# A change to a kernel

A Trainium2 kernel in raw Bass. Each change is traced through the code before it is run; then its result is given, and at the end why.

## The inputs

From the reference program:

~~~python
kernel_name = 'mk_decoder_preln_d1_seqx_r8_c6dde1'
~~~

The reference program's inputs, by name, type and shape:

~~~text
x: float32 [32, 64, 256]
ctx_1024: float32 [32, 64, 128]
fside_BxSx2_0: float32 [32, 64, 2]
L0_attn_Wq: float32 [256, 2048]
L0_attn_bq: float32 [2048]
L0_attn_Wk: float32 [256, 128]
L0_attn_bk: float32 [128]
L0_attn_Wv: float32 [256, 128]
L0_attn_bv: float32 [128]
L0_attn_Wo: float32 [2048, 256]
L0_attn_bo: float32 [256]
L0_xattn_Wq: float32 [256, 256]
L0_xattn_Wkv: float32 [128, 512]
L0_xattn_Wout: float32 [256, 256]
L0_xattn_bout: float32 [256]
L0_ffn_gate_w: float32 [16, 256]
L0_ffn_expert_up_w: float32 [16, 352, 256]
L0_ffn_expert_down_w: float32 [16, 256, 176]
L0_ffn_shared_up_w: float32 [704, 256]
L0_ffn_shared_down_w: float32 [256, 352]
~~~

## The kernel

This version passes the check below. Parts that the changes do not touch are left out, as marked.

~~~python
from contextlib import ExitStack
import concourse.bass as bass
from concourse import mybir
ALU = mybir.AluOpType
ACT = mybir.ActivationFunctionType
AX = mybir.AxisListType
F32 = mybir.dt.float32
BF16 = mybir.dt.bfloat16
I32 = mybir.dt.int32
U32 = mybir.dt.uint32
P = 128
D = 256
C2 = D // P
SEQ = 64
TOK = 2048
T = TOK // P
HEADS, HD = 32, 8
CTX = 128
E, TOPK, GROUPS, TOPG = 16, 4, 4, 2
INTER = 176
HALF_I = INTER // 2
SI = 352
SC = (SI + P - 1) // P
SIP = SC * P
# ... lines 25 to 30 stand in the diff
ACC = TOK + P
EPS = 1e-5
XSCALE = float(HD) ** -0.5
ASCALE = 1.0 / 128.0
TWO_PI_HI = 6.28125
TWO_PI_LO = 6.283185307179586 - 6.28125
ROUND = 1.5 * 2.0 ** 23
PI_IN = 3.1415925
AHEAD = 3
def decoder_kernel(nc, x, ctxT, pos, wk, wv, bk, bv, wo, bo, xwq, xwk, xwv, xwout, xbout, gate, upw, downw,
                   supw, sdownw, identity, identity_b, head_mask, inject_rows, before, rope_freq, region_base, iota_e,
                   token_ids, pad_rows, tile_ids, ones_f, ones_b, out):
    with ExitStack() as ctx:
# ... lines 44 to 49 left out
        scores = ctx.enter_context(nc.psum_tensor("scores", [P, 2048], F32))
        B4, B5, B6, B7 = (ctx.enter_context(nc.psum_tensor(f"bank{k}", [P, 512], F32)) for k in range(4, 8))
        SB = [scores[:, 512 * k:512 * k + 512] for k in range(4)]
# ... lines 53 to 80 left out
        sup_s = sb("sup_s", [P, C2, 2, SIP])
        sdown_s = sb("sdown_s", [P, SC, D])
        xres = sb("xres", [P, T, D])
        xn3T_all = sb("xn3T_all", [P, T, D])
        cosT = sb("cosT", [P, TOK])
        sinT = sb("sinT", [P, TOK])
        prob = sb("prob", [P, 2048])
# ... lines 88 to 116 left out
        kblk = sb("kblk", [P, 2, 2, 8, SEQ])
# ... lines 118 to 157 left out
        tail_i = sb("tail_i", [1, E], I32)
        cpad = sb("cpad", [P, E])
        cfl = sb("cfl", [P, E])
        cgt = sb("cgt", [P, E])
        nt = sb("nt", [P, E])
        tend = sb("tend", [P, E])
        past = sb("past", [P, E])
# ... lines 165 to 172 stand in the diff
        sil = xn1[:, 0:INTER]
        act_ = xn2[:, 0:INTER]
        aT = xn2T[0:HALF_I, :].rearrange("p (c q) -> p c q", c=2)
        spare = {(eng.engine, k): eng.alloc_register(f"spare{k}") for eng in (nc.vector, nc.gpsimd, nc.tensor) for k in range(3)}
# ... lines 177 to 195 stand in the diff
            return buf[:, bass.ds(t, 1), :].rearrange("p a d -> p (a d)")
        def hold(eng, count, k=0):
            if isinstance(count, int):
                return count
            eng.reg_add(spare[eng.engine, k], count, 0)
            return spare[eng.engine, k]
        def past_wait(eng):
            eng.wait_ge(S["zero_set"], 5)
        def fin_part(k, q):
            place = ((cosT[:], sinT[:]), (prob[:], probT[:].rearrange("p c q -> p (c q)")))[k // 2][q]
# ... lines 206 to 211 stand in the diff
            for n in range(AHEAD + 1):
                body(n, lambda k, n=n: k <= n)
            with eng.Fori(AHEAD + 1, T - 1) as n:
                body(n, lambda k: True)
            for n in range(T - 1, T + AHEAD):
                body(n, lambda k, n=n: n - k < T)
        posb = xn3T_all[:, 0:8, :].rearrange("p t d -> p (t d)")
        angle = xn3T_all[:, 8:16, :].rearrange("p t d -> p (t d)")
        LN = [{what: f"{what}{k}" for what in ("bn", "agg", "lnv", "rs0", "nt", "rstd")} for k in range(3)]
        @block.sync
        def _(sp):
            sp.dma_start(ident[:], identity).then_inc(S["ident_in"], 16)
            sp.dma_start(tile_of(xres, 0), x[0:P, :]).then_inc(S["x0_in"], 16)
            sp.dma_start(wk_s[:], wk.rearrange("(c p) n -> p c n", p=P)).then_inc(S["w1_in"], 16)
            sp.dma_start(wv_s[:], wv.rearrange("(c p) n -> p c n", p=P)).then_inc(S["w1_in"], 16)
            sp.dma_start(bk_s[:], bk.rearrange("(p a) -> p a", a=1)).then_inc(S["w1_in"], 16)
            sp.dma_start(bv_s[:], bv.rearrange("(p a) -> p a", a=1)).then_inc(S["w1_in"], 16)
            sp.dma_start(bo_s[:], bo.partition_broadcast(P)).then_inc(S["w1_in"], 16)
            sp.dma_start(prob[:].rearrange("p (h n) -> p h n", n=D),
                          wo.rearrange("(h d) n -> d h n", d=P)[:, 0:8, :]).then_inc(S["wo_in"], 16)
            sp.dma_start(probT[:].rearrange("p c q -> p (c q)").rearrange("p (h n) -> p h n", n=D),
                          wo.rearrange("(h d) n -> d h n", d=P)[:, 8:16, :]).then_inc(S["wo_in"], 16)
# ... lines 234 to 297 left out
        def _(pool):
# ... lines 299 to 311 left out
            pool.tensor_tensor(wob, wob, wob2, op=ALU.add).then_inc(S["wosum_step"], 1)
            for k, w in enumerate((1024, 512)):
                pool.wait_ge(S["wosum_step"], k + 1)
                pool.tensor_tensor(wob[:, 0:w], wob[:, 0:w], wob[:, w:2 * w], op=ALU.add).then_inc(S["wosum_step"], 1)
            pool.wait_ge(S["wosum_step"], 3)
            pool.tensor_tensor(wosum[:], wob[:, 0:D], wob[:, D:2 * D], op=ALU.add).then_inc(S["wosum_done"], 1)
# ... lines 318 to 324 left out
                pool.tensor_tensor(xbo[:], tile_of(xres, t), bo_s[:], op=ALU.add).then_inc(S["xbo_done"], 1)
# ... lines 326 to 330 left out
                    pool.tensor_copy(tile_of(xn3T_all, d), xn3T[:]).then_inc(S["xn3T_kept"], 1)
# ... lines 332 to 336 left out
                    pool.tensor_copy(xrow[:, 0:D], xn3[:]).then_inc(S["row_done"], 1)
                    pool.tensor_copy(xrow[:, D:D + 1].bitcast(I32), tokid[:, bass.ds(d, 1)]).then_inc(S["tok_done"], 1)
                if live(0):
                    pool.wait_ge(S["ks_done"], n + 1)
                    pool.tensor_tensor(kT[:], kr[:], ks[:], op=ALU.add).then_inc(S["kT_done"], 1)
# ... lines 342 to 363 left out
                    pool.tensor_tensor(xbout1[:], tile_of(xres, b), xbout_s[:], op=ALU.add).then_inc(S["xbout_done"], 1)
            loop1(pool, step)
            pool.wait_ge(S["acc_zeroed"], 32 * (ACC // P))
            def add(t, k, seen):
# ... lines 368 to 375 left out
            for k in range(RING):
                add(k, k, None if k < 2 else 16 * (k // 2))
            with pool.Fori(1, RT // RING) as g:
                for k in range(RING):
                    add(g * RING + k, k, g * 16 * (RING // 2) + 16 * (k // 2))
        @block.scalar
        def _(act):
            act.dma_start(freq[:], rope_freq).then_inc(S["pos_in"], 16)
            act.dma_start(posb, pos).then_inc(S["pos_in"], 16)
            act.preload_act_table_set("natural_log_exp_and_others")
            def rsqrt(k, t):
# ... lines 387 to 390 left out
                act.activation(rs[:], lnv[:], ACT.Exp, scale=-0.5).then_inc(S[LN[k]["rs0"]], 1)
            def next_xn1T(t):
                act.wait_ge(S["xn1Tp_done"], t + 1)
                act.activation(xn1T[:], B4[:, 0:D], ACT.Copy).then_inc(S["xn1T_ev"], 1)
            def next_qkv(t):
                act.wait_ge(S["qkv1_done"], t + 1)
                act.activation(kT1[:], B4[:, 0:P], ACT.Identity, bias=bk_s[:]).then_inc(S["kT1_ev"], 1)
                act.activation(vT1[:], B4[:, P:2 * P], ACT.Identity, bias=bv_s[:]).then_inc(S["vT1_ev"], 1)
                act.activation(v1[:], B4[:, 2 * P:3 * P], ACT.Copy).then_inc(S["v1_ev"], 1)
# ... lines 400 to 406 stand in the diff
            act.activation(cosT[:], posb, ACT.Sin, scale=-1.0, bias=1.5707963267948966).then_inc(S["cos_done"], 1)
            act.preload_act_table_set("natural_log_exp_and_others")
            def probabilities(t, h):
                act.wait_ge(S["inj_done"], 2 * t + 1 + h)
                if h == 0 and not first(t):
                    act.wait_ge(S["tp_done"], 4 * t)
                act.activation(prob[:, 1024 * h:1024 * h + 1024], scores[:, 1024 * h:1024 * h + 1024],
                               ACT.Exp, scale=XSCALE).then_inc(S["prob_done"], 1)
            def quarter(t, q, bank):
# ... lines 416 to 421 stand in the diff
                    probabilities(c, 1)
                    quarter(c, 1, B7)
                if live(0):
                    for h, name in ((0, "p1a"), (1, "p1b")):
                        r = slice(SEQ * h, SEQ * h + SEQ)
                        if h == 0:
                            act.wait_ge(S["nmx1_done"], a + 1)
                            if not first(a):
                                act.wait_ge(S["p1n_done"], a)
                        act.activation(p1[r, r], B5[r, r], ACT.Exp, bias=nmx1[r, :], scale=ASCALE,
                                       accum_out=sum1[r, :]).then_inc(S[name], 1)
                if live(3):
                    act.wait_ge(S["lsh_done"], d + 1)
                    act.activation(lex[:], lsh[:], ACT.Exp, accum_out=lsum[:]).then_inc(S["lex_done"], 1)
                if more(n):
                    rsqrt(0, n + 1)
                if live(2):
                    quarter(c, 3, B7)
                if live(1):
                    act.wait_ge(S["xn2Tp_done"], b + 1)
                    act.activation(xn2T[:], B6[:, 0:D], ACT.Copy).then_inc(S["xn2T_ev"], 1)
                if live(0):
                    act.wait_ge(S["p1Tp_done"], a + 1)
# ... lines 445 to 453 stand in the diff
                    rsqrt(2, c)
                if more(n):
                    next_xn1T(n + 1)
                if live(1):
                    act.wait_ge(S["v_done"], b + 1)
                    if first(b):
                        act.wait_ge(S["vblk_set"], 3)
                    for hp in range(2):
                        r = slice(64 * hp, 64 * hp + 64)
                        act.activation(vblk[r, :, :, hp, 0:8],
                                       B5[r, :].rearrange("p (b c h d) -> p b c h d", b=2, h=2, d=HD)[:, :, :, hp, :],
                                       ACT.Copy).then_inc(S["vblk_ev"], 1)
                if live(1):
                    act.wait_ge(S["mTp_done"], b + 1)
                    act.activation(mT[:], B6[:, 0:64].bitcast(BF16), ACT.Copy).then_inc(S["mT_ev"], 1)
                if more(n):
# ... lines 470 to 485 stand in the diff
            def routed_tile(t, k, more):
                act.wait_ge(S["up_done"], t + 1)
                act.activation(sil, SB[0][:, 0:INTER], ACT.Silu).then_inc(S["sil_done"], 1)
                if more:
                    transposed(k, t + 2)
                act.wait_ge(S["aTp_done"], t + 1)
                act.activation(aT.rearrange("p c q -> p (c q)"), SB[2][0:HALF_I, 0:2 * P], ACT.Copy).then_inc(S["aT_ev"], 1)
# ... lines 493 to 495 left out
            with act.Fori(1, RT // RING - 1) as g:
# ... lines 497 to 501 left out
        def _(dve):
# ... lines 503 to 518 left out
            def ln_step3(k, t):
                _, _, rs, ntm, rstd = ln[k]
                dve.wait_ge(S[LN[k]["nt"]], 2 * t + 2)
                dve.tensor_scalar(rstd[:], ntm[:, 1:2], 1.5, rs[:], ALU.add, ALU.mult).then_inc(S[LN[k]["rstd"]], 1)
            def ln_step4(k, t, dst, name):
                mv, _, _, _, rstd = ln[k]
                dve.wait_ge(S[LN[k]["rstd"]], t + 1)
                dve.tensor_scalar(dst[:], tile_of(xres, t), mv[:, 0:1], rstd[:], ALU.subtract, ALU.mult).then_inc(S[name], 1)
            dve.wait_ge(S["zero_set"], 5)
            dve.wait_ge(S["x0_in"], 16)
# ... lines 529 to 532 left out
            ln_step4(0, 0, xn1, "xn1_done")
            dve.wait_ge(S["pos_in"], 32)
            st_n = [0]
            def turn(ins):
                ins.then_inc(S["angle_step"], 1)
                st_n[0] += 1
                dve.wait_ge(S["angle_step"], st_n[0])
            turn(dve.tensor_scalar(angle, posb, freq[:, 0:1], None, ALU.mult))
            turn(dve.tensor_scalar(cosT[:], angle, 1.0 / 6.283185307179586, ROUND, ALU.mult, ALU.add))
# ... lines 542 to 548 stand in the diff
                dve.wait_ge(S["tp_done"], 4 * t + q + 1)
                dve.tensor_copy(probT[:, 4 * q:4 * q + 4, :].rearrange("p c q -> p (c q)"), B4[:]).then_inc(S["tpD_ev"], 1)
            R = 13
            def after(d, k):
                dve.wait_ge(S["r_step"], d * R + k)
            def after_for_max(d, k):
                held = hold(dve, d * R + k)
                past_wait(dve)
                dve.wait_ge(S["r_step"], held)
            def best_groups(d, t, with_ln):
                dve.wait_ge(S["lex_done"], d + 1)
                dve.reciprocal(lrs[:], lsum[:]).then_inc(S["r_step"], 1)
# ... lines 561 to 563 left out
                dve.tensor_scalar(prb[:], lex[:], lrs[:], None, ALU.mult).then_inc(S["r_step"], 1)
# ... lines 565 to 567 left out
                dve.reduce_max(gmax[:, 0:GROUPS], prb[:].rearrange("p (g e) -> p g e", g=GROUPS), AX.X).then_inc(S["r_step"], 1)
# ... lines 569 to 577 left out
                dve.tensor_copy(gidf[:], gidx[:, 0:TOPG]).then_inc(S["r_step"], 1)
# ... lines 579 to 582 left out
                dve.tensor_tensor(gm[:], ghot[:, 0, :], ghot[:, 1, :], op=ALU.add).then_inc(S["r_step"], 1)
# ... lines 584 to 586 left out
            def weigh_experts(d, c, with_ln):
                dve.wait_ge(S["eidx_done"], d + 1)
                dve.tensor_copy(eidf[:], eidx[:, 0:TOPK]).then_inc(S["eidf_done"], 1)
# ... lines 590 to 592 left out
                dve.tensor_scalar(wsum1[:], wsum[:], 1e-20, None, ALU.add).then_inc(S["r_step"], 1)
# ... lines 594 to 599 left out
                dve.tensor_reduce(self32[:], ehot[:].rearrange("p k e -> p e k"), AX.X, ALU.add).then_inc(S["r_step"], 1)
                dve.reciprocal(wrec[:], wsum1[:]).then_inc(S["wrec_done"], 1)
# ... lines 602 to 604 left out
                dve.tensor_copy(sel[:], self32[:]).then_inc(S["sel_done"], 1)
                dve.tensor_tensor(msel[:], msc[:], self32[:], op=ALU.mult).then_inc(S["msel_done"], 1)
                if with_ln:
                    if not first(c):
                        dve.wait_ge(S["row_done"], c)
                    ln_step4(2, c, xn3, "xn3_done")
                dve.wait_ge(S["wrec_done"], d + 1)
                dve.wait_ge(S["msel_done"], d + 1)
                if not first(d):
                    dve.wait_ge(S["scattered"], d * 16 * TOPK)
                dve.tensor_scalar(xrow[:, D + 1:ROW], msel[:], wrec[:], None, ALU.mult).then_inc(S["cw_done"], 1)
            def slots_products(d):
                dve.wait_ge(S["slotE_done"], d + 1)
                dve.tensor_tensor(slot4[:], ehot[:], slotE[:, None, :].to_broadcast([P, TOPK, E]), op=ALU.mult) \
                    .then_inc(S["slot4_done"], 1)
            def slots_sums(d):
                dve.wait_ge(S["slot4_done"], d + 1)
                dve.reduce_sum(slotf[:], slot4[:], AX.X).then_inc(S["slotf_done"], 1)
# ... lines 623 to 628 stand in the diff
                    quarter(c, 0)
                if live(0):
                    dve.wait_ge(S["s1_done"], a + 1)
                    for h in range(2):
                        r = slice(SEQ * h, SEQ * h + SEQ)
                        dve.reduce_max(mx1[r, :], B5[r, r], AX.X).then_inc(S["mx1_done"], 1)
                if live(4):
                    slots_products(n - 4)
                if live(0):
                    dve.wait_ge(S["mx1_done"], 2 * a + 2)
                    dve.tensor_scalar(nmx1[:], mx1[:], -ASCALE, None, ALU.mult).then_inc(S["nmx1_done"], 1)
                if live(3):
                    dve.wait_ge(S["gate_done"], d + 1)
                    dve.reduce_max(lmx[:], B6[:, 0:E], AX.X).then_inc(S["lmx_done"], 1)
                if live(4):
                    slots_sums(n - 4)
                if live(3):
                    dve.wait_ge(S["lmx_done"], d + 1)
                    dve.tensor_scalar(lsh[:], B6[:, 0:E], lmx[:], None, ALU.subtract).then_inc(S["lsh_done"], 1)
# ... lines 648 to 651 left out
                if more(n):
                    dve.bn_stats(st[:], tile_of(xres, n + 1)).then_inc(S["bn0"], 1)
                if more(n):
                    ln_aggregate(0, n + 1)
                if live(0):
                    dve.wait_ge(S["p1a"], a + 1)
                    dve.wait_ge(S["p1b"], a + 1)
                    dve.reciprocal(rsum1[:], sum1[:]).then_inc(S["rsum1_done"], 1)
                    dve.wait_ge(S["rsum1_done"], a + 1)
                    dve.tensor_scalar(p1n[:], p1[:], rsum1[:], None, ALU.mult).then_inc(S["p1n_done"], 1)
                if live(3):
                    best_groups(d, n + 1, more(n))
                elif more(n):
                    ln_step1(0, n + 1)
                    ln_step2(0, n + 1)
                    ln_step3(0, n + 1)
                    ln_step4(0, n + 1, xn1, "xn1_done")
                if live(1):
                    dve.wait_ge(S["q_done"], b + 1)
# ... lines 671 to 676 stand in the diff
                    dve.reciprocal(rden[:, :, None], av[:, :, 8:9]).then_inc(S["rden_done"], 1)
# ... lines 678 to 683 stand in the diff
                    dve.tensor_tensor(tile_of(xres, a), B7[:, 0:D], xbo[:], op=ALU.add).then_inc(S["x1_done"], 1)
                    held = hold(dve, a + 1)
                    past_wait(dve)
                    dve.wait_ge(S["x1_done"], held)
                    ln_stats(1, a)
                if live(1):
                    maxima(b, 0)
                if live(2):
# ... lines 692 to 697 stand in the diff
                if live(2):
                    held = hold(dve, c + 1)
                    past_wait(dve)
                    dve.wait_ge(S["x2_done"], held)
                    dve.bn_stats(st[:], tile_of(xres, c)).then_inc(S["bn2"], 1)
                if live(3):
                    after_for_max(d, 10)
                    dve.max_index(eidx[:], etop[:], msc[:]).then_inc(S["eidx_done"], 1)
                    dve.reduce_sum(wsum[:], etop[:, 0:TOPK], AX.X).then_inc(S["ws_step"], 1)
                if live(2):
                    ln_aggregate(2, c)
                if live(1):
                    maxima(b, 1)
                    dve.wait_ge(S["max_done"], 2 * b + 2)
                    dve.tensor_scalar(mstack[:, :, 0:8], mS[:], -1.0, None, ALU.mult).then_inc(S["mhi_done"], 1)
                if live(0):
                    ln_step1(1, a)
                if live(1):
                    dve.wait_ge(S["mhi_done"], b + 1)
                    dve.scalar_tensor_tensor(mstack[:, :, 8:16], mS[:], -1.0, mstack[:, :, 0:8], ALU.mult, ALU.subtract) \
                        .then_inc(S["mlo_done"], 1)
                if live(0):
                    ln_step2(1, a)
                if live(3):
                    weigh_experts(d, c, live(2))
                elif live(2):
                    if not first(c):
                        dve.wait_ge(S["row_done"], c)
                    ln_step1(2, c)
# ... lines 727 to 732 stand in the diff
                        dve.wait_ge(S["cos_done"], 1)
                        dve.wait_ge(S["sin_done"], 1)
                    else:
                        dve.wait_ge(S["kT_done"], a)
                    rope(B7, kr, ks, a, "ks_done")
                    ln_step3(1, a)
                if live(2):
                    dve.wait_ge(S["xn3Tp_done"], c + 1)
                    if not first(c):
                        dve.wait_ge(S["xn3T_kept"], c)
                    dve.tensor_copy(xn3T[:], B6[:, 0:D]).then_inc(S["xn3T_ev"], 1)
                if live(3):
                    dve.wait_ge(S["pre_done"], d + 1)
                    dve.tensor_tensor(slotE[:], B5[:, 0:E], base_e[:], op=ALU.add).then_inc(S["slotE_done"], 1)
                    dve.tensor_tensor(macc[:], macc[:], sel[:], op=ALU.add).then_inc(S["macc_done"], 1)
                if live(0):
                    ln_step4(1, a, xn2, "xn2_done")
            def maxima(t, h):
                dve.wait_ge(S["s_done"], 2 * t + 1 + h)
                dve.reduce_max(mS[:, 2 * h:2 * h + 2, :], scores[:, 1024 * h:1024 * h + 1024]
                               .rearrange("p (r h k) -> p r h k", r=2, k=SEQ), AX.X).then_inc(S["max_done"], 1)
# ... lines 754 to 761 left out
            slots_whole(T - 1)
            dve.wait_ge(S["cnt_done"], 1)
            tn = [0]
            def then(ins):
                ins.then_inc(S["t_step"], 1)
                tn[0] += 1
                dve.wait_ge(S["t_step"], tn[0])
            then(dve.tensor_copy(cnt[:], B5[:, 0:E]))
            then(dve.tensor_tensor(tail_f[:], cnt[0:1, :], base_e[0:1, :], op=ALU.add))
            dve.tensor_copy(tail_i[:], tail_f[:]).then_inc(S["tab_done"], 1)
            then(dve.tensor_scalar(cpad[:], cnt[:], 1.0 / P, (P - 1.0) / (2 * P), ALU.mult, ALU.add))
            then(dve.tensor_scalar(cfl[:], cpad[:], ROUND, None, ALU.add))
            then(dve.tensor_scalar(nt[:], cfl[:], ROUND, None, ALU.subtract))
            then(dve.tensor_tensor_scan(tend[:], onesf[:, 0:E], nt[:], 0.0, ALU.mult, ALU.add))
            then(dve.tensor_scalar(past[:], tend[:], tileid[:], None, ALU.is_le))
            then(dve.reduce_sum(tcols[:, 2:3], past[:], AX.X))
            then(dve.tensor_tensor(rowt[:], past[:], nt[:], op=ALU.mult))
            then(dve.reduce_sum(tcols[:, 3:4], rowt[:], AX.X))
            then(dve.tensor_scalar(tcols[:, 1:2], tcols[:, 2:3], E - 1.0, None, ALU.min))
            then(dve.tensor_scalar(cgt[:, 0:1], tcols[:, 2:3], float(E), float(P), ALU.is_lt, ALU.mult))
            then(dve.tensor_tensor(cgt[:, 1:2], tileid[:], tcols[:, 3:4], op=ALU.subtract))
            then(dve.tensor_tensor(cgt[:, 2:3], cgt[:, 0:1], cgt[:, 1:2], op=ALU.mult))
            dve.scalar_tensor_tensor(tcols[:, 0:1], tcols[:, 2:3], float(REGION), cgt[:, 2:3], ALU.mult, ALU.add) \
# ... lines 785 to 803 stand in the diff
            dve.wait_ge(S["tab_done"], 2)
            def gated(t):
                dve.wait_ge(S["sil_done"], t + 1)
                dve.tensor_tensor(act_, sil, SB[0][:, INTER:2 * INTER], op=ALU.mult).then_inc(S["a_done"], 1)
            def weighted(t, k):
                dve.wait_ge(S["dn_done"], t + 1)
                e = dve.value_load(tabT[0:1, 1, bass.ds(t, 1)], min_val=0, max_val=E - 1)
                dve.tensor_scalar(y[k], SB[1][:, 0:D], xg[k][:, bass.ds(e + (D + 1), 1)], None, ALU.mult).then_inc(S["y_done"], 1)
# ... lines 812 to 815 left out
            with dve.Fori(1, RT // RING) as g:
# ... lines 817 to 820 left out
            for k in range(4):
                dve.wait_ge(S[f"fin_in{k}"], 32)
                part = xres[:, FT * k:FT * (k + 1), :]
                dve.tensor_tensor(part, part, fin_part(k, 0), op=ALU.add).then_inc(S["fin_step"], 1)
                dve.wait_ge(S["fin_step"], k + 1)
                dve.tensor_tensor(part, part, fin_part(k, 1), op=ALU.add).then_inc(S["fin_add"], 1)
        @block.tensor
        def _(pe):
            pe.wait_ge(S["ident_in"], 16)
            pe.wait_ge(S["w1_in"], 80)
            def transpose2(bank, src):
                for h in range(2):
                    last = pe.transpose(bank[:, h * P:h * P + P], src[:, h * P:h * P + P], ident[:])
                return last
            def quarter(bank, q):
                for j in range(4):
                    cc = 4 * q + j
                    last = pe.transpose(bank[:, j * P:j * P + P], prob[:, cc * P:cc * P + P], ident[:])
                return last
            def av(c0, c1):
                for cc in range(c0, c1):
                    for s_ in range(2):
                        r = slice(SEQ * s_, SEQ * s_ + SEQ)
                        last = pe.matmul(B4[r, 18 * cc:18 * cc + 18], probT[:, cc, r],
                                         vblk[:, s_, cc, :, :].rearrange("p h d -> p (h d)"), start=True, stop=True)
                return last
            def next_xn1T(t):
                pe.wait_ge(S["xn1_done"], t + 1)
                transpose2(B4, xn1).then_inc(S["xn1Tp_done"], 1)
            def scores_of(f, r_):
                g = slice(64 * r_, 64 * r_ + 64)
                for s_ in range(2):
                    q = slice(SEQ * s_, SEQ * s_ + SEQ)
                    last = pe.matmul(SB[2 * f + r_][q, :], qT[g, f, q], kblk[g, f, s_, :, :].rearrange("p h k -> p (h k)"),
                                     start=True, stop=False, skip_group_check=True)
                return last
            def next_qkv(t):
                pe.wait_ge(S["xn1T_ev"], t + 1)
                for i, w in enumerate((wk_s, wv_s)):
                    for h in range(C2):
                        pe.matmul(B4[:, i * P:i * P + P], w[:, h, :], xn1T[:, h * P:h * P + P], start=h == 0, stop=h == 1)
# ... lines 862 to 867 stand in the diff
                    pe.wait_ge(S["prob_done"], 2 * c + 1)
                    if live(0):
                        pe.wait_ge(S["v1_ev"], a + 1)
                    else:
                        pe.wait_ge(S["o2_done"], c)
                    quarter(B4, 0).then_inc(S["tp_done"], 1)
                if live(0):
                    pe.wait_ge(S["kT1_ev"], a + 1)
                    pe.wait_ge(S["vT1_ev"], a + 1)
                    if live(3) and not first(d):
                        pe.wait_ge(S["slotE_done"], d)
                    elif live(2):
                        pe.wait_ge(S["vblk_ev"], 2 * b)
                    elif not first(a):
                        pe.wait_ge(S["oT1_ev"], a)
                    pe.matmul(B5[:, 0:P], vT1[:], kT1[:], start=True, stop=True).then_inc(S["s1_done"], 1)
                if live(2):
                    if live(0):
                        pe.wait_ge(S["ks_done"], a)
                    else:
                        pe.wait_ge(S["ks_done"], T)
                    quarter(B7, 1).then_inc(S["tp_done"], 1)
                if live(3):
                    pe.wait_ge(S["xn3T_ev"], d + 1)
                    for h in range(C2):
                        last = pe.matmul(B6[:, 0:E], xn3T[:, h * P:h * P + P], gate_s[:, h, :], start=h == 0, stop=h == 1)
                    last.then_inc(S["gate_done"], 1)
                if live(2):
                    pe.wait_ge(S["prob_done"], 2 * c + 2)
                    pe.wait_ge(S["tpD_ev"], 2 * c + 1)
# ... lines 898 to 903 stand in the diff
                        pe.wait_ge(S["lsh_done"], d + 1)
                    elif not first(b):
                        pe.wait_ge(S["mT_ev"], b)
                    transpose2(B6, xn2).then_inc(S["xn2Tp_done"], 1)
                if live(2):
                    pe.wait_ge(S["tpD_ev"], 2 * c + 2)
                    pe.wait_ge(S["vblk_ev"], 2 * c + 2)
                    av(0, 8)
                if live(1):
                    pe.wait_ge(S["xn2T_ev"], b + 1)
                    for f in range(2):
                        for v in range(2):
                            o = (2 * f + v) * P
                            for h in range(C2):
                                last = pe.matmul(B6[:, o:o + P], xwq_s[:, h, v, f * P:f * P + P], xn2T[:, h * P:h * P + P],
                                                 start=h == 0, stop=h == 1)
                    last.then_inc(S["q_done"], 1)
                if live(0):
                    pe.wait_ge(S["p1n_done"], a + 1)
                    pe.transpose(B5[:, 0:P], p1n[:], ident[:]).then_inc(S["p1Tp_done"], 1)
                if live(2):
                    pe.wait_ge(S["tpA_ev"], 2 * c + 2)
# ... lines 926 to 929 left out
                if live(2):
                    av(12, 16).then_inc(S["av_done"], 1)
                if live(0):
                    pe.wait_ge(S["oT1_ev"], a + 1)
                    if live(2):
                        pe.wait_ge(S["tpA_ev"], 2 * c + 2)
                    elif live(1):
                        pe.wait_ge(S["ks_done"], a)
                    pe.matmul(B7[:, 0:D], oT1[:], wosum[:], start=True, stop=True).then_inc(S["pr1_done"], 1)
                if live(1):
                    made, read = hold(pe, b + 1), hold(pe, 2 * b, 1)
                    past_wait(pe)
                    pe.wait_ge(S["qT_done"], made)
                    pe.wait_ge(S["kblk_done"], made)
                    if not first(b):
                        pe.wait_ge(S["prob_done"], read)
                    scores_of(0, 0)
                if live(2):
                    pe.wait_ge(S["o2_done"], c + 1)
                    if live(0):
                        pe.wait_ge(S["oT1_ev"], a + 1)
                    else:
                        pe.wait_ge(S["slotE_done"], d)
# ... lines 953 to 958 stand in the diff
                        pe.wait_ge(S["qs_done"], b + 1)
                    else:
                        pe.wait_ge(S["lsh_done"], d + 1)
                    for h in range(C2):
                        last = pe.matmul(B6[:, 0:D], o2T[:, h * P:h * P + P], xwout_s[:, h, :], start=h == 0, stop=h == 1)
                    last.then_inc(S["wout_done"], 1)
                if live(1):
                    scores_of(1, 0)
                    scores_of(1, 1).then_inc(S["s_done"], 1)
                if more(n):
                    if live(2):
                        pe.wait_ge(S["o2_done"], c + 1)
                    else:
                        pe.wait_ge(S["v1_ev"], a + 1)
                    next_xn1T(a + 1)
                if live(1):
                    pe.wait_ge(S["ctxV_in"], 32 * (b + 1))
                    if live(2):
                        pe.wait_ge(S["o2T_ev"], c + 1)
                    for s_ in range(2):
                        last = pe.matmul(B5[:, D * s_:D * s_ + D], ctxV[:, s_, :, :].rearrange("c h k -> c (h k)"),
                                         xwv_s[:], start=True, stop=True)
                    last.then_inc(S["v_done"], 1)
                if live(0):
                    pe.wait_ge(S["ctxK_in"], 16 * (a + 1))
                    pe.wait_ge(S["x1_done"], a + 1)
                    for f in range(2):
                        for v in range(2):
                            o = (2 * f + v) * P
                            last = pe.matmul(B7[:, o:o + P], xwk_s[:, v, f * P:f * P + P], ctxK[:], start=True, stop=True)
                    last.then_inc(S["kp_done"], 1)
                if live(1):
                    pe.wait_ge(S["mlo_done"], b + 1)
                    if live(2):
                        pe.wait_ge(S["x2_done"], c + 1)
                    pe.transpose(B6[:, 0:64].bitcast(BF16), mstack[:].rearrange("p r m -> p (r m)"), identb[:]) \
                        .then_inc(S["mTp_done"], 1)
                if more(n):
                    next_qkv(a + 1)
                if live(1):
                    pe.wait_ge(S["mT_ev"], b + 1)
                    for r_ in range(4):
                        g = slice(32 * r_, 32 * r_ + 32)
# ... lines 1002 to 1007 stand in the diff
                        pe.wait_ge(S["mT_ev"], b + 1)
                    transpose2(B6, xn3).then_inc(S["xn3Tp_done"], 1)
                if live(3):
                    pe.wait_ge(S["sel_done"], d + 1)
                    if not first(d):
                        pe.wait_ge(S["macc_done"], d)
                    if live(1):
                        pe.wait_ge(S["vblk_ev"], 2 * b + 2)
                    elif live(2):
                        pe.wait_ge(S["o2T_ev"], c + 1)
                    pe.matmul(B5[:, 0:E], tri[:], sel[:], start=True, stop=False)
                    pe.matmul(B5[:, 0:E], ones[:], macc[:], start=False, stop=True).then_inc(S["pre_done"], 1)
            next_xn1T(0)
            next_qkv(0)
            pe.wait_ge(S["wosum_done"], 1)
            pe.wait_ge(S["xw_in"], 96)
            pe.wait_ge(S["c1_in"], 176)
# ... lines 1025 to 1056 stand in the diff
            pe.wait_ge(S["rw_in"], 32 * E)
            pe.wait_ge(S["tab_done"], 2)
            pe.wait_ge(S["xs_done"], T)
            def expert(t):
                return pe.value_load(tabT[0:1, 1, bass.ds(t, 1)], min_val=0, max_val=E - 1)
            def rows_in(t, k, g):
                pe.wait_ge(S[f"xg_in{k}"], (g + 1) * 16)
                transpose2(B4, xg[k]).then_inc(S["xTp_done"], 1)
            def up(t, e):
                pe.wait_ge(S["xgT_ev"], t + 1)
                for h in range(C2):
                    last = pe.matmul(SB[0][:, 0:2 * INTER], xgT[:, h * P:h * P + P],
                                     up_s[:, bass.ds(e, 1), h, :].rearrange("p a n -> p (a n)"), start=h == 0, stop=h == 1)
                last.then_inc(S["up_done"], 1)
            def down(t, e):
                pe.wait_ge(S["aT_ev"], t + 1)
                if not first(t):
                    pe.wait_ge(S["y_done"], t)
                for h in range(2):
                    last = pe.matmul(SB[1][:, 0:D], aT[:, h, :], down_s[:, bass.ds(e, 1), h, :].rearrange("p a n -> p (a n)"),
                                     start=h == 0, stop=h == 1)
                last.then_inc(S["dn_done"], 1)
            def gated_T(t):
                pe.wait_ge(S["a_done"], t + 1)
                for h in range(2):
                    last = pe.transpose(SB[2][0:HALF_I, h * P:h * P + P], act_[:, h * HALF_I:h * HALF_I + HALF_I], ident[:])
# ... lines 1083 to 1163 left out
~~~

## The check

Each version is built for the chip and then run in the instruction-level simulator with its race detector on. The run must end, and the outputs must be finite and agree with the reference within bounds. A version can fail by a data race, a semaphore race, a deadlock, NaN or inf, wrong values, a read of memory that it has not written, or a refusal by the build. The simulator fills memory that was never written with NaN and refuses most reads of bytes that still belong to an earlier tile.

## Change 1, to the kernel above

~~~diff
--- before.py
+++ after.py
@@ -25,6 +25,7 @@
 REGION = TOK + P
 ROW = D + 1 + E
 PAD_TILE = E * REGION
+FILL = 5
 FT = T // 4
 RING = 8
 RT = -(-((TOK * TOPK + E * (P - 1)) // P) // RING) * RING
@@ -165,8 +166,8 @@
         rowt = sb("rowt", [P, E])
         tcols = sb("tcols", [P, 4])
         tabT = sb("tabT", [1, 2, P], I32)
-        sg = prob[:, 0:SIP]
-        saT = prob[:, SIP:2 * SIP]
+        kblk_flat = kblk[:].rearrange("p f b h k -> p (f b h k)")
+        sden, srec, sg, saT = (kblk_flat[:, SIP * k:SIP * k + SIP] for k in range(4))
         y = [cosT[:, D * k:D * k + D] for k in range(RING)]
         xg = [(sinT[:], probT[:].rearrange("p c q -> p (c q)"))[k % 2][:, ROW * (k // 2):ROW * (k // 2) + ROW] for k in range(RING)]
         xgT = xn1T
@@ -177,19 +178,19 @@
         e_of = [nc.tensor.alloc_register(f"expert{k}") for k in range(4)]
         block = ctx.enter_context(nc.Block())
         S = {name: sem(name) for name in (
-            "aT_ev aTp_done a_done abs_done acc_zeroed agg0 agg1 agg2 angle angle_step av_done bn0 bn1 bn2 "
-            "c1_in cnt_done cos_done ctxK_in ctxV_in cw_done dn_done eidf_done eidx_done fin_add fin_in0 "
-            "fin_in1 fin_in2 fin_in3 fin_step gate_done ident_in inj_done kT1_ev kT_done kblk_done kp_done "
-            "ks_done lex_done lmx_done lnv0 lnv1 lnv2 lsh_done mT_ev mTp_done macc_done max_done "
-            "mhi_done mlo_done msel_done mx1_done nmx1_done nt0 nt1 nt2 o2T_ev o2Tp_done o2_done oT1_done "
-            "oT1_ev out_done p1T_ev p1Tp_done p1a p1b p1n_done pad_out pads_done pos_in pr1_done pre_done "
-            "prob_done qT_done q_done qkv1_done qs_done r_step rden_done row_done rs00 rs01 rs02 "
-            "rstd0 rstd1 rstd2 rsum1_done rw_in s1_done s_done saT_done scattered sdn_done sel_done sg_done "
-            "sil_done sin_done slot4_done slotE_done slotf_done slots_done supg_done supu_done sw_in t_step "
-            "tabTp_done tab_done tcols_done tok_done tpA_ev tpD_ev tp_done up_done v1_ev vT1_ev v_done "
-            "vblk_ev vblk_set w1_in wo_in wosum_done wosum_step wout_done wrec_done ws_step x0_in x1_done "
-            "x2_done xTp_done x_in xbo_done xbout_done xgT_ev xn1T_ev xn1Tp_done xn1_done xn2T_ev xn2Tp_done "
-            "xn2_done xn3T_ev xn3T_kept xn3Tp_done xn3_done xs_done xw_in y_done zero_set ").split()}
+            "aT_ev aTp_done a_done abs_done acc_zeroed agg0 agg1 agg2 angle_step av_done bn0 bn1 bn2 c1_in "
+            "cnt_done cos_done ctxK_in ctxV_in cw_done dn_done eidf_done eidx_done fin_add fin_in0 fin_in1 "
+            "fin_in2 fin_in3 fin_step gate_done ident_in inj_done kT1_ev kT_done kblk_done kp_done ks_done "
+            "lex_done lmx_done lnv0 lnv1 lnv2 lsh_done mT_ev mTp_done macc_done max_done mhi_done mlo_done "
+            "msel_done mx1_done nmx1_done nt0 nt1 nt2 o2T_ev o2Tp_done o2_done oT1_done oT1_ev out_done "
+            "p1T_ev p1Tp_done p1a p1b p1n_done pad_out pads_done pos_in pr1_done pre_done prob_done qT_done "
+            "q_done qkv1_done qs_done r_step rden_done row_done rs00 rs01 rs02 rstd0 rstd1 rstd2 rsum1_done "
+            "rw_in s1_done s_done saT_done scattered sdn_done sel_done sg_exp sg_step sil_done sin_done "
+            "slot4_done slotE_done slotf_done slots_done supg_done supu_done sw_in t_step tabTp_done "
+            "tab_done tcols_done tok_done tpA_ev tpD_ev tp_done up_done v1_ev vT1_ev v_done vblk_ev vblk_set "
+            "w1_in wo_in wosum_done wosum_step wout_done wrec_done ws_step x0_in x1_done x2_done xTp_done "
+            "x_in xbo_done xbout_done xgT_ev xn1T_ev xn1Tp_done xn1_done xn2T_ev xn2Tp_done xn2_done xn3T_ev "
+            "xn3T_kept xn3Tp_done xn3_done xs_done xw_in y_done zero_set ").split()}
         S.update({f"xg_in{k}": sem(f"xg_in{k}") for k in range(RING)})
         S.update({f"added{k}": sem(f"added{k}") for k in range(2)})
         def tile_of(buf, t):
@@ -206,6 +207,8 @@
             return place.rearrange("p (t d) -> p t d", d=D)[:, FT * (k % 2):FT * (k % 2) + FT, :]
         def first(t):
             return isinstance(t, int) and t == 0
+        def drain(n, k):
+            return isinstance(n, int) and n == T - 1 + k
         def more(n):
             return not isinstance(n, int) or n + 1 < T
         def loop1(eng, body):
@@ -400,7 +403,7 @@
             rsqrt(0, 0)
             next_xn1T(0)
             next_qkv(0)
-            act.wait_ge(S["angle"], 1)
+            act.wait_ge(S["angle_step"], 6)
             act.activation(sinT[:], angle, ACT.Sin, scale=freq[:, 1:2]).then_inc(S["sin_done"], 1)
             act.activation(posb, angle, ACT.Abs).then_inc(S["abs_done"], 1)
             act.wait_ge(S["abs_done"], 1)
@@ -416,6 +419,11 @@
                 act.wait_ge(S["tp_done"], 4 * t + q + 1)
                 act.activation(probT[:, 4 * q:4 * q + 4, :].rearrange("p c q -> p (c q)"), bank[:], ACT.Copy) \
                     .then_inc(S["tpA_ev"], 1)
+            def shared_exp(t):
+                act.wait_ge(S["supg_done"], t + 1)
+                if not first(t):
+                    act.wait_ge(S["sg_step"], 3 * t)
+                act.activation(sden, SB[0][:, 0:SIP], ACT.Exp, scale=-1.0).then_inc(S["sg_exp"], 1)
             def step(n, live):
                 a, b, c, d = n, n - 1, n - 2, n - 3
                 if live(2):
@@ -445,9 +453,13 @@
                     act.activation(p1T[:], B5[:, 0:P], ACT.Copy).then_inc(S["p1T_ev"], 1)
                     act.wait_ge(S["oT1_done"], a + 1)
                     act.activation(oT1[:], B5[:, 0:P], ACT.Identity, bias=bv_s[:]).then_inc(S["oT1_ev"], 1)
+                if drain(n, 2):
+                    shared_exp(0)
                 if live(2):
                     act.wait_ge(S["o2Tp_done"], c + 1)
                     act.activation(o2T[:], B5[:, 0:D], ACT.Copy).then_inc(S["o2T_ev"], 1)
+                if drain(n, 2):
+                    shared_exp(1)
                 if live(0):
                     rsqrt(1, a)
                 if live(2):
@@ -470,16 +482,15 @@
                     next_qkv(n + 1)
                 if live(1):
                     probabilities(b, 0)
+                if drain(n, 2):
+                    shared_exp(2)
+                if drain(n, 3):
+                    shared_exp(3)
             loop1(act, step)
+            shared_exp(FILL - 1)
+            with act.Fori(FILL, T) as t:
+                shared_exp(t)
             act.preload_act_table_set("silu_and_others")
-            def shared(t):
-                act.wait_ge(S["supg_done"], t + 1)
-                if not first(t):
-                    act.wait_ge(S["saT_done"], t)
-                act.activation(sg, SB[0][:, 0:SIP], ACT.Silu).then_inc(S["sg_done"], 1)
-            shared(0)
-            with act.Fori(1, T) as t:
-                shared(t)
             def transposed(k, n):
                 act.wait_ge(S["xTp_done"], n)
                 act.activation(xgT[:], B4[:, 0:D], ACT.Copy).then_inc(S["xgT_ev"], 1)
@@ -542,7 +553,7 @@
             turn(dve.tensor_scalar(cosT[:], cosT[:], ROUND, None, ALU.subtract))
             turn(dve.scalar_tensor_tensor(sinT[:], cosT[:], -TWO_PI_HI, angle, ALU.mult, ALU.add))
             turn(dve.scalar_tensor_tensor(angle, cosT[:], -TWO_PI_LO, sinT[:], ALU.mult, ALU.add))
-            dve.tensor_scalar(angle, angle, PI_IN, -PI_IN, ALU.min, ALU.max).then_inc(S["angle"], 1)
+            dve.tensor_scalar(angle, angle, PI_IN, -PI_IN, ALU.min, ALU.max).then_inc(S["angle_step"], 1)
             dve.wait_ge(S["x_in"], 16)
             dve.wait_ge(S["c1_in"], 176)
             def quarter(t, q):
@@ -623,6 +634,21 @@
             def slots_whole(d):
                 dve.wait_ge(S["slotf_done"], d + 1)
                 dve.tensor_copy(sloti[:], slotf[:]).then_inc(S["slots_done"], 1)
+            def shared_act(t):
+                dve.wait_ge(S["sg_exp"], t + 1)
+                dve.tensor_scalar(sden, sden, 1.0, None, ALU.add).then_inc(S["sg_step"], 1)
+                dve.wait_ge(S["sg_step"], 3 * t + 1)
+                dve.reciprocal(srec, sden).then_inc(S["sg_step"], 1)
+                dve.wait_ge(S["sg_step"], 3 * t + 2)
+                dve.tensor_tensor(sg, srec, SB[0][:, 0:SIP], op=ALU.mult).then_inc(S["sg_step"], 1)
+                dve.wait_ge(S["supu_done"], t + 1)
+                if not first(t):
+                    dve.wait_ge(S["sdn_done"], t)
+                dve.wait_ge(S["sg_step"], 3 * t + 3)
+                dve.tensor_tensor(saT, sg, SB[1][:, 0:SIP], op=ALU.mult).then_inc(S["saT_done"], 1)
+            def shared_sum(t):
+                dve.wait_ge(S["sdn_done"], t + 1)
+                dve.tensor_tensor(tile_of(xres, t), SB[2][:, 0:D], tile_of(xres, t), op=ALU.add).then_inc(S["xs_done"], 1)
             def step(n, live):
                 a, b, c, d = n, n - 1, n - 2, n - 3
                 if live(2):
@@ -671,6 +697,8 @@
                     rope(B6, qr, qs, b, "qs_done")
                     dve.wait_ge(S["qs_done"], b + 1)
                     dve.tensor_tensor(qT[:], qr[:], qs[:], op=ALU.add).then_inc(S["qT_done"], 1)
+                if drain(n, 2):
+                    shared_act(0)
                 if live(2):
                     dve.wait_ge(S["av_done"], c + 1)
                     av = B4[:, 0:HEADS * 9].rearrange("p (h d) -> p h d", d=9)
@@ -678,6 +706,9 @@
                     dve.wait_ge(S["rden_done"], c + 1)
                     dve.tensor_tensor(o2[:].rearrange("p (h d) -> p h d", d=HD), av[:, :, 0:HD],
                                       rden[:, :, None].to_broadcast([P, HEADS, HD]), op=ALU.mult).then_inc(S["o2_done"], 1)
+                if drain(n, 2):
+                    shared_act(1)
+                    shared_sum(0)
                 if live(0):
                     dve.wait_ge(S["pr1_done"], a + 1)
                     dve.wait_ge(S["xbo_done"], a + 1)
@@ -692,6 +723,9 @@
                     dve.wait_ge(S["wout_done"], c + 1)
                     dve.wait_ge(S["xbout_done"], c + 1)
                     dve.tensor_tensor(tile_of(xres, c), B6[:, 0:D], xbout1[:], op=ALU.add).then_inc(S["x2_done"], 1)
+                if drain(n, 3):
+                    shared_act(3)
+                    shared_sum(2)
                 if live(3):
                     after_for_max(d, 9)
                     dve.max(etop[:], msc[:]).then_inc(S["r_step"], 1)
@@ -727,6 +761,9 @@
                     ln_step2(2, c)
                     ln_step3(2, c)
                     ln_step4(2, c, xn3, "xn3_done")
+                if drain(n, 2):
+                    shared_act(2)
+                    shared_sum(1)
                 if live(0):
                     dve.wait_ge(S["kp_done"], a + 1)
                     if first(a):
@@ -785,19 +822,9 @@
                 .then_inc(S["tcols_done"], 1)
             dve.wait_ge(S["tabTp_done"], 1)
             dve.tensor_copy(tabT[:].rearrange("a b t -> a (b t)"), B5[0:1, 0:2 * P]).then_inc(S["tab_done"], 1)
-            def shared_act(t):
-                dve.wait_ge(S["sg_done"], t + 1)
-                dve.wait_ge(S["supu_done"], t + 1)
-                if not first(t):
-                    dve.wait_ge(S["sdn_done"], t)
-                dve.tensor_tensor(saT, sg, SB[1][:, 0:SIP], op=ALU.mult).then_inc(S["saT_done"], 1)
-            def shared_sum(t):
-                dve.wait_ge(S["sdn_done"], t + 1)
-                dve.tensor_tensor(tile_of(xres, t), SB[2][:, 0:D], tile_of(xres, t), op=ALU.add).then_inc(S["xs_done"], 1)
-            shared_act(0)
-            shared_act(1)
-            shared_sum(0)
-            with dve.Fori(2, T) as t:
+            shared_act(FILL - 1)
+            shared_sum(FILL - 2)
+            with dve.Fori(FILL, T) as t:
                 shared_act(t)
                 shared_sum(t - 1)
             shared_sum(T - 1)
@@ -862,6 +889,23 @@
                 for h in range(C2):
                     last = pe.matmul(B4[:, 2 * P:3 * P], xn1T[:, h * P:h * P + P], wv_s[:, h, :], start=h == 0, stop=h == 1)
                 last.then_inc(S["qkv1_done"], 1)
+            def shared_up(t):
+                for v, name in ((0, "supg_done"), (1, "supu_done")):
+                    if not first(t):
+                        pe.wait_ge(S[("sg_step", "saT_done")[v]], (3, 1)[v] * t)
+                    for j in range(SC):
+                        for h in range(C2):
+                            last = pe.matmul(SB[v][:, j * P:j * P + P], sup_s[:, h, v, j * P:j * P + P],
+                                             xn3T_all[:, bass.ds(t, 1), h * P:h * P + P].rearrange("p a q -> p (a q)"),
+                                             start=h == 0, stop=h == 1)
+                    last.then_inc(S[name], 1)
+            def shared_down(t):
+                pe.wait_ge(S["saT_done"], t + 1)
+                if not first(t):
+                    pe.wait_ge(S["xs_done"], t)
+                for j in range(SC):
+                    last = pe.matmul(SB[2][:, 0:D], saT[:, j * P:j * P + P], sdown_s[:, j, :], start=j == 0, stop=j == SC - 1)
+                last.then_inc(S["sdn_done"], 1)
             def step(n, live):
                 a, b, c, d = n, n - 1, n - 2, n - 3
                 if live(2):
@@ -898,6 +942,10 @@
                     quarter(B4, 2).then_inc(S["tp_done"], 1)
                     pe.wait_ge(S["tpA_ev"], 2 * c + 1)
                     quarter(B7, 3).then_inc(S["tp_done"], 1)
+                if drain(n, 2):
+                    pe.wait_ge(S["sw_in"], 32)
+                    pe.wait_ge(S["xn3T_kept"], FILL)
+                    shared_up(0)
                 if live(1):
                     pe.wait_ge(S["xn2_done"], b + 1)
                     if live(3):
@@ -953,6 +1001,9 @@
                     transpose2(B5, o2).then_inc(S["o2Tp_done"], 1)
                 if live(1):
                     scores_of(0, 1).then_inc(S["s_done"], 1)
+                if drain(n, 2):
+                    shared_up(1)
+                    shared_down(0)
                 if live(2):
                     pe.wait_ge(S["o2T_ev"], c + 1)
                     if live(1):
@@ -1002,6 +1053,12 @@
                         last = pe.matmul(SB[r_], mT[g, :], inj[g, :], start=False, stop=True, skip_group_check=True)
                         if r_ % 2:
                             last.then_inc(S["inj_done"], 1)
+                if drain(n, 2):
+                    shared_up(2)
+                    shared_down(1)
+                if drain(n, 3):
+                    shared_up(3)
+                    shared_down(2)
                 if live(2):
                     pe.wait_ge(S["xn3_done"], c + 1)
                     if live(1):
@@ -1025,32 +1082,13 @@
             loop1(pe, step)
             pe.wait_ge(S["macc_done"], T)
             pe.matmul(B5[:, 0:E], ones[:], macc[:], start=True, stop=True).then_inc(S["cnt_done"], 1)
-            pe.wait_ge(S["sw_in"], 32)
             pe.wait_ge(S["xn3T_kept"], T)
-            def shared_up(t):
-                for v, name in ((0, "supg_done"), (1, "supu_done")):
-                    if not first(t):
-                        pe.wait_ge(S[("sg_done", "saT_done")[v]], t)
-                    for j in range(SC):
-                        for h in range(C2):
-                            last = pe.matmul(SB[v][:, j * P:j * P + P], sup_s[:, h, v, j * P:j * P + P],
-                                             xn3T_all[:, bass.ds(t, 1), h * P:h * P + P].rearrange("p a q -> p (a q)"),
-                                             start=h == 0, stop=h == 1)
-                    last.then_inc(S[name], 1)
-            def shared_down(t):
-                pe.wait_ge(S["saT_done"], t + 1)
-                if not first(t):
-                    pe.wait_ge(S["xs_done"], t)
-                for j in range(SC):
-                    last = pe.matmul(SB[2][:, 0:D], saT[:, j * P:j * P + P], sdown_s[:, j, :], start=j == 0, stop=j == SC - 1)
-                last.then_inc(S["sdn_done"], 1)
-            shared_up(0)
+            shared_up(FILL - 1)
+            shared_down(FILL - 2)
             pe.wait_ge(S["tcols_done"], 1)
             pe.matmul(B5[0:1, 0:P], tcols[:, 0:1], ident[:], start=True, stop=True)
             pe.matmul(B5[0:1, P:2 * P], tcols[:, 1:2], ident[:], start=True, stop=True).then_inc(S["tabTp_done"], 1)
-            shared_up(1)
-            shared_down(0)
-            with pe.Fori(2, T) as t:
+            with pe.Fori(FILL, T) as t:
                 shared_up(t)
                 shared_down(t - 1)
             shared_down(T - 1)
~~~

### Trace

1. Hunks in order.
   - `FILL = 5` is added.
   - `sg`, `saT` move from `prob` to `kblk`, joined by `sden`, `srec`.
   - The semaphore list drops `angle`, `sg_done` and gains `sg_exp`, `sg_step`.
   - `drain(n, k)` is added.
   - ACT waits `angle_step` 6 instead of `angle` 1.
   - ACT gets `shared_exp` (Exp of SB[0] into `sden`), called at drain steps and after the loop; the Silu version goes.
   - DVE's clamp increments `angle_step`; `shared_act`/`shared_sum` move up, and the add, reciprocal and product become three DVE ops.
   - PE's `shared_up`/`shared_down` move up, with calls at n = 17, 18 and after the loop. The Fori loops start at 5.

2. Constants. T = 2048/128 = 16. `loop1` runs n = 0..3, a Fori 4..14, then 15..18. `drain(n,2)` holds only at n = 17, `drain(n,3)` only at n = 18. The Fori index is not an int, so it gives False. At n = 17, `n - k < T` makes live(2), live(3), live(4) true, with c = 15, d = 14. At n = 18 only live(3), live(4) hold, d = 15.

3. Is 6 the right `angle_step` count? The printed turns are angle, cosT (scale and round), cosT (subtract), sinT, angle: five. The clamp makes six, and each turn waits its own count before the next op, so the clamp is the last to land. All increments come from DVE. The old name `angle` has no printed use left.

4. Space and shape of the new views. `kblk` is 2·2·8·64 = 2048 elements per partition; four slices of 384 end at 1536. It is made by the same `sb(name, shape)` form as `prob`, so the dtype is the same. No new SBUF is allocated, and the number of semaphores stays the same (two out, two in).

5. Is `kblk` free when `sden` is first written? Its readers are the `scores_of` matmuls, under live(1), last at n = 16. ACT writes `sden` after `act.wait_ge(S["supg_done"], t + 1)`, an increment on a PE matmul at n = 17; the Trainium skill's TensorE page says matmuls complete in program order, so the reads have ended. The writers ended before `pe.wait_ge(S["kblk_done"], made)`. DVE's first writes to `srec`, `sg`, `saT` follow `sg_exp`, which inherits that order. No `kblk` consumer runs at n = 17 in the printed lines.

6. Are the scores banks free? SB[0] and SB[1] are read by `probabilities(15, 0)` at n = 16, SB[2] and SB[3] by `probabilities(15, 1)` at n = 17. PE at n = 17 passes `prob_done` 2·15+1 = 31 and 2·15+2 = 32 before `shared_up(0)`. DVE's `maxima(15, ·)` feeds `mhi_done`, `mlo_done`, the transpose and the inject matmuls, all earlier on PE. Hence no bank is shared in time.

7. Inputs of the early `shared_up`. Tiles 0..3 are used in the drain and tile 4 after it; `xn3T_kept` 5 covers tiles 0..4. Those copies come from one Pool stream, and PE waits `xn3T_kept` T before tile 4 anyway. `sw_in` 32 now blocks PE inside n = 17; the DMA lines are left out, so whether their issue depends on a later step cannot be seen.

8. Deadlock at n = 17. PE order: quarters and gate, `shared_up(0)`, av, transpose of o2, `shared_up(1)`, `shared_down(0)`, wout, `shared_up(2)`, `shared_down(1)`, xn3 transpose, pre.
   - ACT reaches `shared_exp(0)` after lex and the quarters, whose `tp_done` values precede `shared_up(0)`.
   - DVE `shared_act(0)` needs `sg_exp` 1 and `supu_done` 1: both available. It gives `sg_step` 3, `saT_done` 1. Then o2 needs `av_done`, which PE issues after `shared_up(0)` without needing the shared results.
   - PE's `shared_up(1)` needs `sg_step` 3 and `saT_done` 1: met. `shared_down(0)` needs `saT_done` 1.
   - ACT copies o2T, then `shared_exp(1)` needs `supg_done` 2, `sg_step` 3. DVE `shared_act(1)` needs `sg_exp` 2, `supu_done` 2, `sdn_done` 1; `shared_sum(0)` gives `xs_done` 1.
   - wout needs o2T; x2 follows on DVE. `shared_up(2)` needs `sg_step` 6, `saT_done` 2, and `shared_down(1)` needs `xs_done` 1: met by DVE before x2.
   - Could ACT's `shared_exp(2)` block `rsqrt(2, 15)`? It stands after that rsqrt. DVE's `xn3_done` comes inside `weigh_experts`, before `shared_act(2)`; `shared_sum(1)` needs `sdn_done` 2, issued by PE before its xn3 wait. No cycle.

9. n = 18. PE: gate(15), `shared_up(3)` needs `sg_step` 9, `saT_done` 3; `shared_down(2)` needs `xs_done` 2. All come from DVE's n = 17. ACT does lex, then `shared_exp(3)`. DVE does `best_groups(15)`, then `shared_act(3)` with `sdn_done` 3, and `shared_sum(2)`; the later pre matmul needs only `sel_done`, which follows. Progress holds.

10. After the loop. PE: cnt, `shared_up(4)` (`sg_step` 12, `saT_done` 4), `shared_down(3)` (`xs_done` 3), then `tcols_done`. DVE computes the table first, with no shared wait in it, then `shared_act(4)`, `shared_sum(3)`. At t = 5: up needs `sg_step` 15, `saT_done` 5; down(4) needs `xs_done` 4, which `shared_sum(3)` gives. At t = 10 the waits are 30, 10 and 9; at t = 15 they are 45, 15 and 14. Last, `shared_down(15)` and `shared_sum(15)` bring `xs_done` to 16 = T.

11. Reuse hazards in `shared_act`. ACT rewrites `sden` only after `sg_step` 3t, past all its readers. PE rewrites SB[0] after 3t, SB[1] after `saT_done` t. `saT` is rewritten after `sdn_done` t. `sg` is rewritten at t after its read by the saT product of t-1 on the same engine: between them DVE waits `sg_step` 3t+2, from later instructions of its strict FIFO, so the read is over. Each same-engine read-after-write (`sden`, `srec`, `sg`) has its own wait, as the Trainium skill's VectorE page demands.

12. Operand legality and values. Each product takes one SBUF and one PSUM input, within the one-PSUM-input rule; outputs are SBUF. x·1/(1+exp(-x)) is silu. A padded column with x = 0 gives 0·0.5 = 0. Exp runs under the loaded `natural_log_exp_and_others`, and Silu's set is loaded after the last `shared_exp`. In `shared_up`, start on each 128-column group clears bank bits, but every group ends before the next starts.

13. Early `shared_sum(0..2)` changes `xres` tiles 0..2. At n = 17, 18 the printed `xres` readers use tile c = 15; the earlier tiles' statistics were taken by DVE itself, and Pool's xbout read precedes x2 by `xbout_done`. `prob` loses its shared contents, which only removes accesses before the final loads.

14. Weighing: no fault follows from the printed lines. The riskiest new access is the early write of SB[0]..SB[2] and `kblk` at n = 17, closed by `pe.wait_ge(S["prob_done"], 2 * c + 2)` and the `supg_done` wait. What stays open is the hidden `sw_in` issue point, where a late issue would give a hang. The forecast is a pass.

Verdict before the run: it passes the check (chance of passing: 86 in 100).

### Result

The version passed the check.

## Why change 1 passed

A near version failed with a data race:

~~~text
RaceCondition: Single-core race (core 0)
READ(xn3T_all) without proper synchronization with prior op WRITE(xn3T_all) which is Pool instruction #187, but this READ is only synchronized with Pool instructions through #182.
Prior Instruction I-965 :  PL TensorCopy wait:S[xn3T_ev]>=16 out=[dt.float32@xn3T_all_set+3840:[[4096, 128], [1, 256]]] in=[dt.float32@xn3T_set:[[256, 128], [1, 256]]]  update:S[xn3T_kept]++1
[cut]
~~~

From that version to this one:

~~~diff
--- before.py
+++ after.py
@@ -1083,4 +1083,5 @@
             pe.wait_ge(S["macc_done"], T)
             pe.matmul(B5[:, 0:E], ones[:], macc[:], start=True, stop=True).then_inc(S["cnt_done"], 1)
+            pe.wait_ge(S["xn3T_kept"], T)
             shared_up(FILL - 1)
             shared_down(FILL - 2)
~~~

The deciding point is the pair of PE waits on `xn3T_kept`. The change splits one guard over all shared tiles in two: `pe.wait_ge(S["xn3T_kept"], FILL)` in the drain covers tiles 0 to 4, and `pe.wait_ge(S["xn3T_kept"], T)` after the loop covers up to tile 15, before `shared_up(FILL - 1)` and the Fori from 5 to 15.

The near version lacks that second line. The message's write is at offset 3840 = 15·256, which is tile 15. It is a Pool TensorCopy that adds one to `xn3T_kept`, and the read was ordered only through Pool #182, not #187. The reader is not named; likely it is `shared_up(15)` in the last Fori trip, the only printed PE read of that tile. The kept `macc_done` wait did not order that copy. Why the order reached #182 is not shown.

The rule, from the message, is that a reader must be ordered after the Pool write itself. The GPSIMD page of the Trainium skill agrees that completion gates whatever waits on the instruction's semaphore. The early shared work also holds: `prob_done` 32 frees the score banks, and `sg_step`, `saT_done`, `sdn_done` and `xs_done` pace the reuse.

On a chip. No chip run of this version is shown, and a pass in the simulator leaves that open.

The trace in hindsight. The forecast was right. Step 7 met the deciding line, "PE waits `xn3T_kept` T before tile 4 anyway", but did not say that tile 15 rests on it; step 14 ranked another access as riskiest.

Step 9 is false: "the later pre matmul needs only `sel_done`". At n = 18, d = 15, it also waits `macc_done` 15; DVE gives that at n = 17, so progress stands.

Step 13 is false for n = 18: "At n = 17, 18 the printed `xres` readers use tile c = 15". There c = 16 and live(2) is false.

The counts 45, 15 and 14 at t = 15 recompute correctly. Step 7 left the `sw_in` DMA, whose lines are left out, open; the pass settles that it causes no hang in the simulator.

To carry over. When part of a loop is hoisted ahead of a full-count wait under a smaller count, check that the full-count wait still stands before the first tile beyond the smaller count, up to the last trip.
